# A change to a kernel

A Trainium2 kernel in raw Bass. Each change is traced through the code before it is run; then its result is given, and at the end why.

## The inputs

From the reference program:

~~~python
kernel_name = 'mk_adaln_d1_jaxref_r4_8d4f0b'
~~~

The reference program's inputs, by name, type and shape:

~~~text
L0_attn_x: float32 [8, 512, 256]
L0_attn_Wq: float32 [256, 256]
L0_attn_bq: float32 [256]
L0_attn_Wk: float32 [256, 256]
L0_attn_bk: float32 [256]
L0_attn_Wv: float32 [256, 256]
L0_attn_bv: float32 [256]
L0_attn_Wo: float32 [256, 256]
L0_attn_bo: float32 [256]
L0_ffn_weight: float32 [256, 256]
L0_ffn_bias: float32 [256]
L0_c: float32 [8, 256]
L0_wmod: float32 [256, 1536]
~~~

## The kernel

This version passes the check below. Parts that the changes do not touch are left out, as marked.

~~~python
from contextlib import ExitStack
import concourse.bass as bass
from concourse import mybir
ALU = mybir.AluOpType
ACT = mybir.ActivationFunctionType
F32 = mybir.dt.float32
F32R = mybir.dt.float32r
BF16 = mybir.dt.bfloat16
F8 = mybir.dt.float8e4
AX_X = mybir.AxisListType.X
P = 128
HEADS = 16
# ... lines 13 to 18 left out
def adaln_block(nc, x, wq, bq, wk, bk, wv, bv, wo, bo, wf, bf, cond, wmod, out):
    B, L, D = x.shape
    NT = L // P
    NC = D // P
# ... lines 23 to 26 left out
    MODS = wmod.shape[1] // D
    assert P % DH == 0 and L == 512 and D == 256
    OFFS = [0]
    while 2 * max(OFFS[-1], 1) < L or OFFS[-1] == 0:
        OFFS.append(max(1, 2 * OFFS[-1]))
    NO = len(OFFS)
# ... lines 33 to 37 left out
    SHIFTED = [n for n in range(NO) if 0 < OFFS[n] < P]
# ... lines 39 to 42 left out
    GA, GB, CB, SB = range(4)
    NROWS = 4
    NSPLIT = 3
    NX1 = 3
    rows_dram = nc.dram_tensor("mod_rows", [B, NROWS, D], F32, kind="Internal")
    cols_dram = nc.dram_tensor("mod_cols", [B, P, 2 * NC], F32, kind="Internal")
    bias_dram = nc.dram_tensor("gated_biases", [B, NSPLIT, 2, D], BF16, kind="Internal")
    v_dram = nc.dram_tensor("v_rows", [2, P + L, D], F32, kind="Internal")
    bq_dram = nc.dram_tensor("q_bias_rows", [1, NSPLIT, D], BF16, kind="Internal")
    with ExitStack() as ctx:
        def sb(name, shape, dt=F32):
            return ctx.enter_context(nc.sbuf_tensor(name, shape, dt))
        def sem(name):
            return ctx.enter_context(nc.semaphore(name))
        ps01, ps23, ps45, ps67 = (ctx.enter_context(nc.psum_tensor(f"ps{i}", [P, 2, 512], F32)) for i in range(4))
        ident = sb("ident", [P, P])
# ... lines 59 to 62 left out
        ones3 = sb("ones3", [NSPLIT, L], BF16)
        w_raw = sb("w_raw", [P, 5, NC, D])
        wT = sb("wT", [P, 5, NC, D])
# ... lines 66 to 68 left out
        bias_q = sb("bias_q", [NSPLIT, D], BF16)
        wf_amax = sb("wf_amax", [P, NC * NB])
        wf_scale = sb("wf_scale", [P, NC * NB])
        wf_inv = sb("wf_inv", [P, NC * NB])
# ... lines 73 to 80 stand in the diff
        cols8 = sb("cols8", [P, B, 2 * NC])
        row_ga = sb("row_ga", [P, 1, D])
# ... lines 83 to 85 left out
        x_in = sb("x_in", [P, NT, D])
        x_norm = sb("x_norm", [P, NT, D])
        dump = sb("dump", [P, NT, D])
        hT = sb("hT", [P, NC, L])
        kT = sb("kT", [P, 2, NC, L])
# ... lines 91 to 94 left out
        v_shift = sb("v_shift", [P, len(SHIFTED), NT, D])
        v_mean = sb("v_mean", [P, NC])
        attnT = w_raw[:, 0:2, :, :].rearrange("p a c k -> p (a c k)").rearrange("p (c l) -> p c l", l=L)
        sum1, negmean1, sq1, var1, rstd1, shift1 = (sb(nm, [P, NT]) for nm in
                                                    ("sum1", "negmean1", "sq1", "var1", "rstd1", "shift1"))
        sum2, negmean2, sq2, var2, rstd2, shift2 = (sb(nm, [P, NT]) for nm in
# ... lines 101 to 103 left out
        prod = sb("prod", [P, NO, NC, L])
# ... lines 105 to 114 left out
        scores = ps67[:, :, :].rearrange("p k (t c) -> p (k t) c", c=TCOL)[:, :, 0:NS * HEADS].rearrange(
            "p t (s h) -> p t s h", h=HEADS)
        wo_g = sb("wo_g", [P, NC, D])
        wf_g = sb("wf_g", [P, NC, D])
# ... lines 119 to 125 stand in the diff
        q8 = sb("q8", [P, NT * D], F8)
        xd = zq[:, :].rearrange("p (t c) -> p t c", c=D)
        xdT = w_raw[:, 2:4, :, :].rearrange("p a c k -> p (a c k)").rearrange("p (c l) -> p c l", l=L)
        outb = sb("outb", [P, NT, D])
        cond_sb, cond_e, cond_r, silu = (h2[0:B, i, :] for i in range(NT))
        brow = zq[0:B, 0:2 * D].rearrange("b (i c) -> b i c", c=D)
        bq_row, bq_rest = (zq[0:1, i * D:i * D + D] for i in (2, 3))
        sgn, mag = outb[0:B, 0:2, :], outb[0:B, 2:4, :]
# ... lines 134 to 140 left out
        s_brow = sem("bias_rows_loaded")
        s_w_in = [sem(f"{nm}_loaded") for nm in ("wq", "wk", "wv", "wo", "wf")]
        s_wmod = [sem(f"wmod_{nm}_loaded") for nm in ("columns", "rows")]
        s_spill = sem("modulation_spilled")
        s_const = sem("constants_made")
        s_cset = sem("setup_dve_step")
        s_aset = sem("setup_act_step")
        s_pset = sem("setup_pe_step")
        s_wTe = sem("weights_transposed")
        s_split = sem("gated_biases_split")
        s_xin = sem("x_in_loaded")
# ... lines 152 to 157 left out
        s_xres = sem("x_res_loaded")
        s_out = sem("out_stored")
        s_ln1 = sem("layer_norm1_act_step")
        s_ln1d = sem("layer_norm1_dve_step")
        s_var1 = sem("layer_norm1_variance_ready")
        s_rs1 = sem("layer_norm1_pool_step")
        s_ln2 = sem("layer_norm2_act_step")
        s_ln2d = sem("layer_norm2_dve_step")
        s_var2 = sem("layer_norm2_variance_ready")
# ... lines 167 to 169 left out
        s_hT = sem("hT_ready")
        s_q = sem("q_in_psum")
        s_kp = sem("k_in_psum")
        s_k = sem("k_ready")
# ... lines 174 to 176 left out
        s_v = sem("v_ready")
        s_vpad = sem("v_rows_padded")
        s_vout = sem("v_rows_spilled")
        s_shift = [sem(f"v_shifted_by_{OFFS[n]}") for n in SHIFTED]
        s_prod = sem("qk_products_ready")
# ... lines 182 to 187 left out
        s_d = sem("scores_less_max")
# ... lines 189 to 212 left out
        CONST_SUM = 6 + 4 * NC
        CONST_ALL = CONST_SUM + NO + 1
        SETUP_COLS, SETUP_MOD, SETUP_ROWS, SETUP_WF = 6, 7, 14, 20
        NBQ, NGATED = 5, 5
        NLN1, NRS1, NLN2, NLN2D, NRS2 = 3, 2, 3, 3, 2
        NPOST = 3
        NSM = 5
        TILE = [(t // 2, (t % 2) * D) for t in range(NT)]
        LAST = B - 1
        STEPS = range(-3, LAST)
        TAIL = LAST - 3
# ... lines 224 to 236 left out
        def modulate(engine, ops, b):
            engine.wait_ge(s_rowm, 16 * b + 16)
            engine.wait_ge(s_x1n, b + 1)
            ops.tensor_tensor(x1_norm[:, :, :], x1_norm[:, :, :], rows_mod[:, 0:1, :].broadcast_to([P, NT, D]),
                              ALU.mult).then_inc(s_mod, 1)
# ... lines 242 to 244 left out
            ops.tensor_tensor(h2[:, :, :], x1_norm[:, :, :], rows_mod[:, 1:2, :].broadcast_to([P, NT, D]),
                              ALU.add).then_inc(s_h2, 1)
        block = ctx.enter_context(nc.Block())
        @block.sync
# ... lines 249 to 275 stand in the diff
                sp.wait_ge(s_xnorm, b)
                sp.dma_start(x_in[:, :, :], tokens(x[b])).then_inc(s_xin, 16)
            def load_cols(b):
                sp.wait_ge(s_hT, NC * b)
                sp.dma_start(cols[:, :], cols_dram.ap()[b]).then_inc(s_cols, 16)
            def load_rows_mod(b):
                if b > 0:
                    sp.wait_ge(s_h2, b)
                sp.dma_start(rows_mod[:, :, :], rows_dram.ap()[b, CB:SB + 1].partition_broadcast(P)).then_inc(s_rowm, 16)
            def load_row_gb(b):
                if b > 0:
                    sp.wait_ge(s_wfg, b)
                sp.dma_start(row_gb[:, :, :], rows_dram.ap()[b, GB:GB + 1].partition_broadcast(P)).then_inc(s_rowgb, 16)
            def load_row_ga(b):
                if b > 0:
                    sp.wait_ge(s_wog, b)
                sp.dma_start(row_ga[:, :, :], rows_dram.ap()[b, GA:GA + 1].partition_broadcast(P)).then_inc(s_rowga, 16)
            def load_bias_att(b):
                if b > 0:
                    sp.wait_ge(s_yp, b)
                sp.dma_start(bias_att[:, :], bias_dram.ap()[b, :, 0]).then_inc(s_batt, 16)
            def load_bias_ffn(b):
                if b > 0:
                    sp.wait_ge(s_ffp, 2 * b)
                sp.dma_start(bias_ffn[:, :], bias_dram.ap()[b, :, 1]).then_inc(s_bffn, 16)
            def load_x_res(b):
                sp.wait_ge(s_x1, b)
                sp.dma_start(x_res[:, :, :], tokens(x[b])).then_inc(s_xres, 16)
            def spill_v(b):
                sp.wait_ge(s_v, NC * (b + 1))
                sp.dma_start(tokens(v_dram.ap()[b % 2, P:]), v_base[:, b % 2, :, :]).then_inc(s_vout, 16)
                sp.wait_ge(s_vout, 16 * b + 16)
            def shift_v(b, n):
                i = SHIFTED.index(n)
                if b > 0:
                    sp.wait_ge(s_pv, NO * (b - 1) + n + 1)
                first = P - OFFS[n]
                sp.dma_start(v_shift[:, i, :, :],
                             tokens(v_dram.ap()[b % 2, first:first + L])).then_inc(s_shift[i], 16)
            def store(b):
                sp.wait_ge(s_outb, 2 * b + 2)
                sp.dma_start(tokens(out[b]), outb[:, :, :]).then_inc(s_out, 16)
            def store_last(half_):
                sp.wait_ge(s_outb, 2 * LAST + half_ + 1)
                t = slice(2 * half_, 2 * half_ + 2)
                sp.dma_start(tokens(out[LAST])[:, t, :], outb[:, t, :]).then_inc(s_out, 16)
            sp.wait_ge(s_cset, SETUP_COLS)
            sp.dma_start(cols_dram.ap().rearrange("b p k -> p b k"), cols8[:, :, :]).then_inc(s_spill, 16)
# ... lines 324 to 349 stand in the diff
                if has(b - 2):
                    load_rows_mod(b - 1)
                if has(b - 3):
                    load_row_gb(b - 2)
                spill_v(b + 1)
                shift_v(b + 1, 1)
                shift_v(b + 1, 2)
                if has(b + 3):
                    load_cols(b + 3)
                shift_v(b + 1, 3)
                if has(b - 1):
# ... lines 361 to 372 stand in the diff
            load_row_gb(LAST - 2)
            load_bias_att(LAST)
            load_x_res(LAST)
            load_bias_ffn(LAST - 2)
            store(LAST - 3)
            load_row_gb(LAST - 1)
# ... lines 379 to 386 left out
            sp.wait_ge(s_out, 16 * (B + 1))
        @block.gpsimd
        def _(pool):
            nc.gpsimd.memset(ident[:, :], 0.0).then_inc(s_const, 1)
            pool.wait_ge(s_const, 1)
# ... lines 392 to 426 left out
            def gate_projection(b):
                pool.wait_ge(s_rowga, 16 * b + 16)
                if b == 0:
                    pool.wait_ge(s_wTe, 4)
                else:
                    pool.wait_ge(s_yp, b)
                nc.gpsimd.tensor_tensor(wo_g[:, :, :], wT[:, 3, :, :],
                                        row_ga[:, :, :].broadcast_to([P, NC, D]), ALU.mult).then_inc(s_wog, 1)
# ... lines 435 to 442 left out
            def rstd_before(b):
# ... lines 444 to 446 left out
                nc.gpsimd.tensor_tensor(rstd1[:, :], var1[:, :], minus_half[:, :], ALU.pow).then_inc(s_rs1, 1)
                pool.wait_ge(s_rs1, NRS1 * b + 1)
                nc.gpsimd.tensor_tensor(shift1[:, :], negmean1[:, :], rstd1[:, :], ALU.mult).then_inc(s_rs1, 1)
            def rstd_after(b):
                pool.wait_ge(s_var2, b + 1)
                nc.gpsimd.tensor_tensor(rstd2[:, :], var2[:, :], minus_half[:, :], ALU.pow).then_inc(s_rs2, 1)
                pool.wait_ge(s_rs2, NRS2 * b + 1)
                nc.gpsimd.tensor_tensor(shift2[:, :], negmean2[:, :], rstd2[:, :], ALU.mult).then_inc(s_rs2, 1)
            def add(b, n):
# ... lines 456 to 459 left out
                dst = pv_buf[:, b % 2, t:NT, :]
                nc.gpsimd.tensor_tensor(dst, dst, ring(b, n)[:, t:NT, :], ALU.add).then_inc(s_add, 1)
            def add_last(n):
                pool.wait_ge(s_pv, NO * LAST + n + 1)
                if n > LAST_POOL[0]:
                    pool.wait_ge(s_add, NADD * LAST + LAST_POOL.index(n))
# ... lines 466 to 473 stand in the diff
                    gate_ffn(b - 3)
                if has(b):
                    add(b, 1)
                    add(b, 2)
                    add(b, 3)
                    add(b, 4)
# ... lines 480 to 486 stand in the diff
                    rstd_after(b - 1)
                if has(b):
                    add(b, 7)
                    add(b, 8)
                    add(b, 9)
# ... lines 492 to 504 left out
        def _(pe):
            pe.wait_ge(s_const, 3)
            pe.wait_ge(s_cset, 3)
# ... lines 508 to 521 stand in the diff
                if i == 3:
                    pe.wait_ge(s_wTe, 3)
                if i == 4:
                    pe.wait_ge(s_cset, SETUP_WF)
                    pe.wait_ge(s_x1, 1)
                ps = (ps01, ps67, ps45, ps45, ps67)[i]
                for k in range(NC):
                    for c in range(NC):
                        mm = nc.tensor.transpose(ps[:, k, P * c:P * c + P], w_raw[:, i, c, P * k:P * k + P],
                                                 ident[:, :])
                mm.then_inc(s_pset, 1)
            weight_transposes(1)
# ... lines 534 to 572 stand in the diff
                    pe.wait_ge(s_const, 6)
# ... lines 574 to 584 stand in the diff
                if b == 0:
                    pe.wait_ge(s_wTe, 3)
                    pe.wait_ge(s_k, NC)
                else:
                    pe.wait_ge(s_s, 2 * b)
                    pe.wait_ge(s_k, NC * (b + 1))
                for k2 in (1, 0):
                    for t in (2 * k2, 2 * k2 + 1):
                        col = TILE[t][1]
                        for k in range(NC):
                            mm = nc.tensor.matmul(ps23[:, k2, col:col + D], h_cen[:, k, P * t:P * t + P],
                                                  wT[:, 2, k, :], start=(t % 2 == 0 and k == 0),
                                                  stop=(t % 2 == 1 and k == NC - 1), skip_group_check=True)
                    mm.then_inc(s_vp, 1)
            def v_means(b):
                pe.wait_ge(s_hT, NC * (b + 1))
                if b == LAST:
                    pe.wait_ge(s_x1, LAST)
                else:
                    pe.wait_ge(s_d, b + 2)
                if has(b - 2) and b + 1 < LAST:
                    pe.wait_ge(s_xdT, b - 1)
                for c in range(NC):
                    for k in range(NC):
                        mm = nc.tensor.matmul(ps67[:, 0, c:c + 1], wT[:, 2, k, P * c:P * c + P],
                                              h_sum[:, b % 4, k:k + 1], start=(k == 0), stop=(k == NC - 1))
                mm.then_inc(s_vmp, 1)
            def attention_transposes(b):
# ... lines 613 to 617 left out
                for t in range(NT):
                    for c in range(NC):
                        mm = nc.tensor.transpose(ps67[:, c, P * t:P * t + P], pv_buf[:, b % 2, t, P * c:P * c + P],
                                                 ident[:, :])
                mm.then_inc(s_attp, 1)
            def head_sums(b, which):
                pe.wait_ge(s_prod, NO * b + max(SETS[which]) + 1)
# ... lines 625 to 631 stand in the diff
                if which < 2:
                    for c in range(NC):
                        for g, n in enumerate(SETS[which]):
                            mm = nc.tensor.matmul(ps23[32 * g:32 * g + 32, 1, :], sel_sum[:, which, c, :],
                                                  prod[:, n, c, :], start=(c == 0 and which == 0),
# ... lines 637 to 643 stand in the diff
                    for c in range(NC):
                        for i, n in enumerate(SETS[which]):
                            g = 2 * c + i
                            mm = nc.tensor.matmul(ps23[32 * g:32 * g + 32, 0, :], sel_sum[:, 0, c, :],
                                                  prod[:, n, c, :], start=True, stop=True, skip_group_check=True)
                if which:
# ... lines 650 to 659 stand in the diff
                    pe.wait_ge(s_x1, b - 1)
                if has(b - 4):
                    pe.wait_ge(s_outb, 2 * (b - 3))
                for t in range(NT):
                    col = TCOL * (t % 2)
                    nc.tensor.transpose(ps67[:, t // 2, col:col + P], s_sb[:, P * t:P * t + P], ident[:, :])
                for t in range(NT):
                    col = TCOL * (t % 2) + P
                    mm = nc.tensor.matmul(ps67[:, t // 2, col:col + P // 2], s2_sb[:, P * t:P * t + P], fold[:, :],
                                          start=True, stop=True, skip_group_check=True)
                mm.then_inc(s_T, 1)
            def project(b):
# ... lines 672 to 677 left out
                for t in range(NT):
                    k2, col = TILE[t]
                    for k in range(NC):
                        mm = nc.tensor.matmul(ps67[:, k2, col:col + D], attnT[:, k, P * t:P * t + P],
                                              wo_g[:, k, :], start=False, stop=(t % 2 == 1 and k == NC - 1))
                mm.then_inc(s_yp, 1)
            def xd_transposes(b):
# ... lines 685 to 692 left out
                for t in range(NT):
                    for c in range(NC):
                        mm = nc.tensor.transpose(ps[:, c, P * t:P * t + P], xd[:, t, P * c:P * c + P], ident[:, :])
                mm.then_inc(s_xdTp, 1)
            def ffn(b, half_):
                ps = ps67 if b < TAIL else ps23
                if half_ == 0:
# ... lines 700 to 703 left out
                    else:
                        pe.wait_ge(s_s, 2 * B)
# ... lines 706 to 709 left out
                for t in (2 * half_, 2 * half_ + 1):
                    col = TILE[t][1]
                    for k in range(NC):
                        mm = nc.tensor.matmul(ps[:, half_, col:col + D], xdT[:, k, P * t:P * t + P], wf_g[:, k, :],
                                              start=False, stop=(t % 2 == 1 and k == NC - 1))
# ... lines 715 to 723 stand in the diff
                if pre:
                    v_rows(b + 1)
# ... lines 726 to 728 left out
                if ahead:
                    h_transposes(b + 2, 1)
# ... lines 731 to 740 stand in the diff
                if pre:
                    head_sums(b + 1, 0)
# ... lines 743 to 745 left out
                if pre:
# ... lines 747 to 771 left out
        def _(act):
            act.wait_ge(s_cond, 16)
            nc.scalar.activation(cond_e[:, :], cond_sb[:, :], ACT.Exp, scale=-1.0).then_inc(s_aset, 1)
            act.wait_ge(s_pset, 1)
# ... lines 776 to 782 stand in the diff
                for t in range(NT):
                    ins = nc.scalar.activation(dst[:, t, :], src[:, t, :], ACT.Identity,
                                               scale=rstd[:, t:t + 1], bias=shift[:, t:t + 1])
                ins.then_inc(done, 1)
            def sums_before(b):
                act.wait_ge(s_xin, 16 * b + 16)
                for t in range(NT):
# ... lines 790 to 804 stand in the diff
                if b > 0:
                    act.wait_ge(s_hTp, b)
                norm(x_in, x_norm, rstd1, shift1, s_xnorm)
            def sums_after(b):
                act.wait_ge(s_x1, b + 1)
                for t in range(NT):
                    ins = nc.scalar.activation(dump[:, t, :], x1[:, b % NX1, t, :], ACT.Identity,
                                               accum_out=sum2[:, t:t + 1])
                ins.then_inc(s_ln2, 1)
            def squares_after(b):
# ... lines 815 to 817 left out
                nc.scalar.activation(negmean2[:, :], sum2[:, :], ACT.Copy, scale=-1.0 / D).then_inc(s_ln2, 1)
                act.wait_ge(s_ln2, NLN2 * b + 2)
                for t in range(NT):
                    ins = nc.scalar.activation(dump[:, t, :], x1[:, b % NX1, t, :], ACT.Square,
                                               bias=negmean2[:, t:t + 1], accum_out=sq2[:, t:t + 1])
                ins.then_inc(s_ln2, 1)
                act.wait_ge(s_ln2, NLN2 * b + 3)
                nc.scalar.activation(var2[:, :], sq2[:, :], ACT.Copy, scale=1.0 / D, bias=LN_EPS).then_inc(s_var2, 1)
# ... lines 826 to 830 left out
            def h_modulated(b, c):
                act.wait_ge(s_hTp, NC * (b + 1) - c)
                if b == 0:
                    act.wait_ge(s_cset, SETUP_COLS)
                    mod_cols = cols8[:, 0, :]
                else:
                    act.wait_ge(s_cols, 16 * b)
# ... lines 838 to 844 stand in the diff
                act.wait_ge(s_hT, NC * (b + 1))
                if b > 0:
                    act.wait_ge(s_vp, NC * b)
                    act.wait_ge(s_hcen, b)
                nc.scalar.activation(h_off[:, :], h_sum[:, b % 4, :], ACT.Copy, scale=-1.0 / L).then_inc(s_hoff, 1)
                act.wait_ge(s_hoff, b + 1)
                for c in range(NC):
                    ins = nc.scalar.activation(h_cen[:, c, :], hT[:, c, :], ACT.Identity, bias=h_off[:, c:c + 1])
                ins.then_inc(s_hcen, 1)
            def evacuate_k(b, j):
                act.wait_ge(s_kp, NC * (b + 1) - j)
                if b > 1:
                    act.wait_ge(s_prod, NO * (b - 1))
                nc.scalar.activation(kT[:, b % 2, j, :], ps23[:, j, :], ACT.Identity,
                                     bias=bias_cols[:, j:j + 1]).then_inc(s_k, 1)
# ... lines 860 to 866 left out
            def evacuate_attention(b):
# ... lines 868 to 878 left out
                for c in range(NC):
                    ins = nc.scalar.activation(attnT[:, c, :], ps67[:, c, :], ACT.Identity, bias=v_mean[:, c:c + 1])
                ins.then_inc(s_att, 1)
            def evacuate_xd(b):
# ... lines 883 to 885 left out
                ps = ps67 if b < TAIL else ps01
                for c in range(NC):
                    ins = nc.scalar.activation(xdT[:, c, :], ps[:, c, :], ACT.Copy)
                ins.then_inc(s_xdT, 1)
            def quantised(b):
                act.wait_ge(s_const, 3)
# ... lines 892 to 894 left out
                nc.scalar.activation(q8[:, :], zq[:, :], ACT.Identity, bias=tie[:, 0:1],
                                     saturate=False).then_inc(s_q8, 1)
            def exps(b):
                act.wait_ge(s_max, b + 1)
                nc.scalar.activation(em[:, :, :], mx0[:, :, :], ACT.Exp, scale=-INV_SCALE).then_inc(s_em, 1)
                act.wait_ge(s_d, b + 1)
# ... lines 901 to 922 stand in the diff
                if has(b - 3):
                    quantised(b - 3)
                if main:
                    exps(b)
                if b == 0:
                    evacuate_k(1, 1)
# ... lines 929 to 949 left out
                if b == 1:
                    evacuate_weight(4)
# ... lines 952 to 954 left out
                if b >= 0:
                    act.wait_ge(s_T, b + 1)
# ... lines 957 to 962 stand in the diff
            exps(LAST)
            evacuate_xd(LAST - 3)
# ... lines 965 to 977 left out
        def _(dve):
            def chain(s, per, b):
                k = [0]
                def link(ins):
                    k[0] += 1
# ... lines 983 to 990 stand in the diff
                nc.vector.tensor_tensor(mean2[:, :], stats2[:, :, 1], stats2[:, :, 4], ALU.add)
                nc.vector.tensor_tensor(diff2[:, :], stats2[:, :, 1], stats2[:, :, 4], ALU.subtract)
                link(nc.vector.tensor_tensor(var[:, :], stats2[:, :, 2], stats2[:, :, 5], ALU.add))
                nc.vector.tensor_scalar(negmean[:, :], mean2[:, :], -0.5, None, ALU.mult)
                nc.vector.tensor_scalar(var[:, :], var[:, :], 1.0 / D, LN_EPS, ALU.mult, ALU.add)
                link(nc.vector.scalar_tensor_tensor(out=diff2[:, :], in0=diff2[:, :], scalar=0.25, in1=diff2[:, :],
                                                    op0=ALU.mult, op1=ALU.mult))
                nc.vector.tensor_tensor(var[:, :], var[:, :], diff2[:, :], ALU.add).then_inc(done, 1)
                assert k[0] == NLN2D
            link, k = chain(s_cset, 0, 0)
            dve.wait_ge(s_aset, 1)
# ... lines 1002 to 1007 stand in the diff
            linkq(nc.vector.tensor_tensor(bq_rest[:, :], bq_row[:, :], bq_split[:, 0, :], ALU.subtract))
            linkq(nc.vector.tensor_copy(bq_split[:, 1, :], bq_rest[:, :]))
# ... lines 1010 to 1021 stand in the diff
            assert k[0] == SETUP_COLS
# ... lines 1023 to 1038 stand in the diff
                link(nc.vector.tensor_tensor(gated8[:, :, :], rows8[:, GA:GB + 1, :], brow[:, :, :], ALU.mult))
                assert k[0] == SETUP_ROWS
            def setup_ffn_weight():
                link, k = chain(s_cset, 0, 0)
                k[0] = SETUP_ROWS
                dve.wait_ge(s_w_in[4], 16)
                dve.wait_ge(s_const, 3)
                wf_b = w_raw[:, 4, :, :].rearrange("p c (g k) -> p (c g) k", k=BLOCK)
                wf_qb = wf_q[:, :].rearrange("p (g k) -> p g k", k=BLOCK)
                link(nc.vector.tensor_reduce(wf_amax[:, :], wf_b, AX_X, ALU.max, apply_absolute_value=True))
                link(nc.vector.tensor_scalar(wf_scale[:, :], wf_amax[:, :], TO_E4M3 / FP6_MAX, TO_E4M3 * MX_EPS,
                                             ALU.mult, ALU.max))
                link(nc.vector.reciprocal(wf_inv[:, :], wf_scale[:, :]))
                link(nc.vector.tensor_tensor(wf_b, wf_b, over(wf_inv[:, :], BLOCK), ALU.mult))
                link(nc.vector.tensor_scalar(wf_q[:, :], w_raw[:, 4, :, :].rearrange("p c k -> p (c k)"), TIE_DOWN,
# ... lines 1054 to 1062 stand in the diff
                o = OFFS[n]
                nc.vector.tensor_tensor(prod[:, n, :, o:L], ps01[:, :, o:L], kT[:, b % 2, :, 0:L - o],
                                        ALU.mult).then_inc(s_prod, 1)
            def residual(b):
                dve.wait_ge(s_yp, b + 1)
                dve.wait_ge(s_xres, 16 * b + 16)
                nc.vector.tensor_tensor(x1[:, b % NX1], by_token(ps67), x_res[:, :, :], ALU.add).then_inc(s_x1, 1)
            def block_maxima(b):
                link, k = chain(s_post, NPOST, b)
# ... lines 1072 to 1123 left out
            def pv_product(b, n):
# ... lines 1125 to 1141 left out
                else:
                    if NADD * b + n > NRING:
                        dve.wait_ge(s_add, NADD * b + n - NRING)
                    dst = ring(b, n)
# ... lines 1146 to 1152 left out
                nc.vector.tensor_tensor(dst[:, t:NT, :].rearrange("p t (h e) -> p t h e", e=DH),
                                        v_n.rearrange("p t (h e) -> p t h e", e=DH), weights,
                                        ALU.mult).then_inc(s_pv, 1)
            def add_last(n):
# ... lines 1157 to 1161 left out
                dst = pv_buf[:, LAST % 2, t:NT, :]
                nc.vector.tensor_tensor(dst, dst, ring(LAST, n)[:, t:NT, :], ALU.add).then_inc(s_addl, 1)
            def merge_last():
                dve.wait_ge(s_addl, len(LAST_DVE))
# ... lines 1166 to 1172 stand in the diff
                        for n in ns:
                            qk_product(b + 1, n)
# ... lines 1175 to 1210 left out
                pv(7)
                pv(8)
# ... lines 1213 to 1219 stand in the diff
            softmax_weights(LAST)
            pv_product(LAST, 0)
# ... lines 1222 to 1242 left out
            block_maxima(LAST - 1)
            quantise(LAST - 1)
# ... lines 1245 to 1251 stand in the diff
            modulate(dve, nc.vector, LAST)
            block_maxima(LAST)
# ... lines 1254 to 1275 left out
~~~

## The check

Each version is built for the chip and then run in the instruction-level simulator with its race detector on. The run must end, and the outputs must be finite and agree with the reference within bounds. A version can fail by a data race, a semaphore race, a deadlock, NaN or inf, wrong values, a read of memory that it has not written, or a refusal by the build. The simulator fills memory that was never written with NaN and refuses most reads of bytes that still belong to an earlier tile.

## Change 1, to the kernel above

~~~diff
--- before.py
+++ after.py
@@ -73,8 +73,9 @@
         wf_q = sb("wf_q", [P, NC * D], F8)
         siluT = sb("siluT", [P, NC, B])
         pv_buf = sb("pv_buf", [P, RING + NRING, NT, D])
-        wmod_sb = pv_buf[:, 0:3, :, :].rearrange("p a t c -> p (a t c)").rearrange("p (k n) -> p k n", k=NC)
-        mod = pv_buf[0:B, 3:5, :, :].rearrange("p a t c -> p (a t c)")[:, 0:MODS * D].rearrange("b (m n) -> b m n", n=D)
+        n_cols, n_rows = 2 * D, (MODS - 2) * D
+        wmod_cols = pv_buf[:, 0, :, :].rearrange("p t c -> p (t c)").rearrange("p (k n) -> p k n", k=NC)
+        mod_cols = pv_buf[0:B, 1, 0:2, :]
         split8 = sb("split8", [B, NSPLIT, 2, D], BF16)
         bias_att = sb("bias_att", [NSPLIT, D], BF16)
         bias_ffn = sb("bias_ffn", [NSPLIT, D], BF16)
@@ -119,7 +120,9 @@
         x_res = sb("x_res", [P, NT, D])
         x1 = sb("x1", [P, NX1, NT, D])
         rows8 = x1[0:B, NX1 - 1, :, :]
+        wmod_rows = x1[:, 0:2, :, :].rearrange("p a t c -> p (a t c)").rearrange("p (k n) -> p k n", k=NC)
         x1_norm = sb("x1_norm", [P, NT, D])
+        mod_rows = x1_norm[0:B, :, :]
         h2 = sb("h2", [P, NT, D])
         mx_scale = sb("mx_scale", [P, NT * NB])
         zq = sb("zq", [P, NT * D])
@@ -249,27 +252,30 @@
         def _(sp):
             def tokens(ap):
                 return ap.rearrange("(t p) c -> p t c", p=P)
+            sp.dma_start(x_in[:, :, :], tokens(x[0])).then_inc(s_xin, 16)
             sp.dma_start(cond_sb[:, :], cond).then_inc(s_cond, 16)
             sp.dma_start(bq_row[:, :], bq.rearrange("(o c) -> o c", o=1)).then_inc(s_bqrow, 16)
             for i, bias in enumerate((bk, bv)):
                 sp.dma_start(bias_rows[NC * i:NC * i + NC, :], bias.rearrange("(c p) -> c p", p=P)).then_inc(s_small, 16)
             wmod_v = wmod.rearrange("(k p) n -> p k n", p=P)
-            n_cols = 2 * D
-            sp.dma_start(wmod_sb[:, :, 0:n_cols], wmod_v[:, :, 0:n_cols]).then_inc(s_wmod[0], 16)
-            sp.dma_start(x_in[:, :, :], tokens(x[0])).then_inc(s_xin, 16)
+            sp.dma_start(wmod_cols[:, :, :], wmod_v[:, :, 0:n_cols]).then_inc(s_wmod[0], 16)
             def weight(i):
                 v = (wq, wk, wv, wo, wf)[i]
                 sp.dma_start(w_raw[:, i, :, :], v.rearrange("(c p) k -> p c k", p=P)).then_inc(s_w_in[i], 16)
             for i in (1, 0, 2):
                 weight(i)
-            sp.dma_start(wmod_sb[:, :, n_cols:], wmod_v[:, :, n_cols:]).then_inc(s_wmod[1], 16)
             sp.wait_ge(s_bqs, NBQ)
             sp.dma_start(bq_dram.ap(), bq_split[:, :, :]).then_inc(s_bqout, 16)
             weight(3)
-            weight(4)
-            sp.dma_start(brow[:, 0, :], bo.partition_broadcast(B)).then_inc(s_brow, 16)
-            sp.dma_start(brow[:, 1, :], bf.partition_broadcast(B)).then_inc(s_brow, 16)
-            sp.dma_start(x_res[:, :, :], tokens(x[0])).then_inc(s_xres, 16)
+            sp.wait_ge(s_const, CONST_ALL)
+            for i in range(2):
+                sp.dma_start(v_dram.ap()[i, 0:P], v_shift[:, 0, 0, :]).then_inc(s_vpad, 16)
+            def load_rest():
+                weight(4)
+                sp.dma_start(wmod_rows[:, :, :], wmod_v[:, :, n_cols:]).then_inc(s_wmod[1], 16)
+                sp.dma_start(brow[:, 0, :], bo.partition_broadcast(B)).then_inc(s_brow, 16)
+                sp.dma_start(brow[:, 1, :], bf.partition_broadcast(B)).then_inc(s_brow, 16)
+                sp.dma_start(x_res[:, :, :], tokens(x[0])).then_inc(s_xres, 16)
             sp.wait_ge(s_bqout, 16)
             sp.dma_start(bias_q[:, :], bq_dram.ap()[0]).then_inc(s_bq, 16)
             def load_x(b):
@@ -324,26 +330,27 @@
             load_x(1)
             sp.wait_ge(s_spill, 16)
             sp.dma_start(cols[:, :], cols_dram.ap()[1]).then_inc(s_cols, 16)
+            load_rest()
             load_x(2)
+            sp.wait_ge(s_vpad, 32)
+            spill_v(0)
+            for n in SHIFTED[:4]:
+                shift_v(0, n)
             load_cols(2)
-            sp.wait_ge(s_const, CONST_ALL)
-            for i in range(2):
-                sp.dma_start(v_dram.ap()[i, 0:P], v_shift[:, 0, 0, :]).then_inc(s_vpad, 16)
-            spill_v(0)
-            sp.wait_ge(s_vpad, 32)
-            for n in SHIFTED:
+            for n in SHIFTED[4:]:
                 shift_v(0, n)
-            sp.wait_ge(s_cset, SETUP_ROWS)
-            sp.dma_start(rows_dram.ap(), rows8[:, :, :]).then_inc(s_spill, 16)
-            sp.wait_ge(s_spill, 32)
-            load_row_ga(0)
-            load_rows_mod(0)
-            load_row_gb(0)
-            sp.wait_ge(s_split, NGATED)
-            sp.dma_start(bias_dram.ap(), split8[:, :, :, :]).then_inc(s_spill, 16)
-            sp.wait_ge(s_spill, 48)
-            load_bias_att(0)
-            load_bias_ffn(0)
+            def spill_rows():
+                sp.wait_ge(s_cset, SETUP_ROWS)
+                sp.dma_start(rows_dram.ap(), rows8[:, :, :]).then_inc(s_spill, 16)
+                sp.wait_ge(s_spill, 32)
+                load_row_ga(0)
+                load_rows_mod(0)
+                load_row_gb(0)
+                sp.wait_ge(s_split, NGATED)
+                sp.dma_start(bias_dram.ap(), split8[:, :, :, :]).then_inc(s_spill, 16)
+                sp.wait_ge(s_spill, 48)
+                load_bias_att(0)
+                load_bias_ffn(0)
             for b in range(LAST):
                 if has(b + 3):
                     load_x(b + 3)
@@ -361,12 +368,16 @@
                     load_bias_att(b)
                     load_x_res(b)
                 shift_v(b + 1, 4)
-                load_row_ga(b + 1)
+                if b > 0:
+                    load_row_ga(b + 1)
                 shift_v(b + 1, 5)
                 shift_v(b + 1, 6)
                 if has(b - 3):
                     load_bias_ffn(b - 2)
                 shift_v(b + 1, 7)
+                if b == 0:
+                    spill_rows()
+                    load_row_ga(1)
                 if has(b - 3):
                     store(b - 3)
             load_rows_mod(LAST - 1)
@@ -466,8 +477,9 @@
                 dst = pv_buf[:, 1 - LAST % 2]
                 nc.gpsimd.tensor_tensor(dst, dst, ring(LAST, n), ALU.add).then_inc(s_add, 1)
             for b in STEPS:
-                if b == 0:
+                if b == 1:
                     split_gated_biases()
+                    gate_projection(0)
                 if has(b - 2) and b - 2 != LAST:
                     modulate(pool, nc.gpsimd, b - 2)
                 if has(b - 3):
@@ -480,7 +492,8 @@
                 if has(b + 3):
                     rstd_before(b + 3)
                 if has(b):
-                    gate_projection(b)
+                    if b > 0:
+                        gate_projection(b)
                     add(b, 5)
                     add(b, 6)
                 if has(b - 1):
@@ -508,14 +521,14 @@
             for k in range(NC):
                 mm = nc.tensor.transpose(ps23[:, 0, B * k:B * k + B], silu[:, P * k:P * k + P], ident[0:B, 0:B])
             mm.then_inc(s_pset, 1)
-            def modulation(dst, j):
+            def modulation(dst, w, j):
                 for k in range(NC):
-                    mm = nc.tensor.matmul(dst, siluT[:, k, :], wmod_sb[:, k, 512 * j:512 * j + 512],
+                    mm = nc.tensor.matmul(dst, siluT[:, k, :], w[:, k, 512 * j:512 * j + 512],
                                           start=(k == 0), stop=(k == NC - 1))
                 return mm
             pe.wait_ge(s_aset, 2)
             pe.wait_ge(s_wmod[0], 16)
-            modulation(ps45[0:B, 0, :], 0).then_inc(s_pset, 1)
+            modulation(ps45[0:B, 0, :], wmod_cols, 0).then_inc(s_pset, 1)
             def weight_transposes(i):
                 if i < 4:
                     pe.wait_ge(s_w_in[i], 16)
@@ -534,39 +547,42 @@
             weight_transposes(0)
             pe.wait_ge(s_cset, 5)
             for j in range(2 * NC):
-                mm = nc.tensor.transpose(ps23[:, 1, B * j:B * j + B], mod[:, j // NC, P * (j % NC):P * (j % NC) + P],
+                mm = nc.tensor.transpose(ps23[:, 1, B * j:B * j + B], mod_cols[:, j // NC, P * (j % NC):P * (j % NC) + P],
                                          ident[0:B, 0:B])
             pe.wait_ge(s_small, 32)
             mm = nc.tensor.transpose(ps23[:, 1, 64:64 + 2 * NC], bias_rows[:, :], ident[0:2 * NC, 0:2 * NC])
             mm.then_inc(s_pset, 1)
             def other_modulation():
                 pe.wait_ge(s_wmod[1], 16)
-                pe.wait_ge(s_wTe, 2)
-                modulation(ps67[0:B, 0, :], 1)
-                modulation(ps67[0:B, 1, :], 2).then_inc(s_pset, 1)
+                pe.wait_ge(s_d, 1)
+                modulation(ps67[0:B, 0, :], wmod_rows, 0)
+                modulation(ps67[0:B, 1, :], wmod_rows, 1).then_inc(s_pset, 1)
             weight_transposes(2)
             def h_transposes(b, c):
                 if c == 1:
                     pe.wait_ge(s_xnorm, b + 1)
                 if b == 0:
                     pe.wait_ge(s_cset, SETUP_COLS)
+                elif b == 1:
+                    pe.wait_ge(s_wTe, 3)
                 else:
                     pe.wait_ge(s_v, NC * b - c)
+                ps = ps45 if b == 1 else ps23
                 for t in range(NT):
-                    mm = nc.tensor.transpose(ps23[:, c, P * t:P * t + P], x_norm[:, t, P * c:P * c + P], ident[:, :])
+                    mm = nc.tensor.transpose(ps[:, c, P * t:P * t + P], x_norm[:, t, P * c:P * c + P], ident[:, :])
                 mm.then_inc(s_hTp, 1)
             def k_rows(b, j):
                 if j == 1:
-                    pe.wait_ge(s_hT, NC * (b + 1))
                     if b == 0:
                         pe.wait_ge(s_wTe, 1)
                     if b == 1:
                         pe.wait_ge(s_s, 2)
-                for k in range(NC):
+                for k in (1, 0):
+                    pe.wait_ge(s_hT, NC * (b + 1) - k)
                     mm = nc.tensor.matmul(ps23[:, j, :], wT[:, 1, k, P * j:P * j + P], hT[:, k, :],
-                                          start=(k == 0), stop=(k == NC - 1))
+                                          start=(k == 1), stop=(k == 0))
                 mm.then_inc(s_kp, 1)
-            def q_rows(b):
+            def q_rows(b, j):
                 if b == 0:
                     pe.wait_ge(s_wTe, 2)
                     pe.wait_ge(s_bq, 16)
@@ -574,11 +590,10 @@
                 else:
                     pe.wait_ge(s_prod, NO * b)
                 pe.wait_ge(s_hT, NC * (b + 1))
-                for j in range(NC):
-                    nc.tensor.matmul(ps01[:, j, :], bias_q[:, P * j:P * j + P], ones3[:, :], start=True, stop=False)
-                    for k in range(NC):
-                        mm = nc.tensor.matmul(ps01[:, j, :], wT[:, 0, k, P * j:P * j + P], hT[:, k, :],
-                                              start=False, stop=(k == NC - 1))
+                nc.tensor.matmul(ps01[:, j, :], bias_q[:, P * j:P * j + P], ones3[:, :], start=True, stop=False)
+                for k in range(NC):
+                    mm = nc.tensor.matmul(ps01[:, j, :], wT[:, 0, k, P * j:P * j + P], hT[:, k, :],
+                                          start=False, stop=(k == NC - 1))
                 mm.then_inc(s_q, 1)
             def v_rows(b):
                 pe.wait_ge(s_hcen, b + 1)
@@ -625,7 +640,7 @@
                 if which == 0:
                     if b == 0:
                         pe.wait_ge(s_const, CONST_ALL)
-                        pe.wait_ge(s_hT, NC + 1)
+                        pe.wait_ge(s_v, 1)
                     else:
                         pe.wait_ge(s_k, min(NC * (b + 1) + 1, NC * B))
                         pe.wait_ge(s_v, NC * b + 1)
@@ -637,7 +652,7 @@
                                                   stop=(c == NC - 1 and which == 1), skip_group_check=True)
                 else:
                     if b == 0:
-                        pe.wait_ge(s_hT, 2 * NC)
+                        pe.wait_ge(s_v, NC)
                     else:
                         pe.wait_ge(s_k, NC * upto(b + 2))
                         pe.wait_ge(s_v, NC * (b + 1))
@@ -650,10 +665,10 @@
                     mm.then_inc(s_sp, 1)
             def scores_by_token(b):
                 pe.wait_ge(s_s, 2 * b + 2)
-                if b == 0:
+                if b > 0:
+                    pe.wait_ge(s_d, b)
+                if b == 1:
                     pe.wait_ge(s_cset, SETUP_MOD)
-                else:
-                    pe.wait_ge(s_d, b)
                 if b == 2:
                     pe.wait_ge(s_wTe, 5)
                 if has(b - 2):
@@ -715,9 +730,10 @@
                 mm.then_inc(s_ffp, 1)
             for b in STEPS:
                 main, pre, ahead, post = has(b), has(b + 1), has(b + 2), has(b - 3)
-                if pre:
-                    q_rows(b + 1)
-                if b == -1:
+                if pre and b >= 0:
+                    q_rows(b + 1, 0)
+                    q_rows(b + 1, 1)
+                if b == 0:
                     other_modulation()
                 if post:
                     xd_transposes(b - 3)
@@ -731,10 +747,16 @@
                     h_transposes(b + 2, 0)
                 if has(b - 1):
                     project(b - 1)
-                if ahead and b != -1:
+                if b == -2:
+                    k_rows(0, 1)
+                    q_rows(0, 1)
+                    k_rows(0, 0)
+                    q_rows(0, 0)
+                if ahead and b >= 0:
                     k_rows(b + 2, 1)
                     k_rows(b + 2, 0)
                 if b == -1:
+                    pe.wait_ge(s_hT, 2 * NC)
                     weight_transposes(3)
                 if b == 1:
                     weight_transposes(4)
@@ -776,7 +798,7 @@
             nc.scalar.activation(siluT[:, :, :], ps23[:, 0, 0:NC * B].rearrange("p (k b) -> p k b", b=B),
                                  ACT.Copy).then_inc(s_aset, 1)
             def evacuate_weight(i):
-                act.wait_ge(s_pset, (4, 3, 6, 8, 9)[i])
+                act.wait_ge(s_pset, (4, 3, 6, 7, 9)[i])
                 ps = (ps01, ps67, ps45, ps45, ps67)[i]
                 nc.scalar.activation(wT[:, i, :, :], ps[:, :, 0:D], ACT.Copy).then_inc(s_wTe, 1)
             def norm(src, dst, rstd, shift, done):
@@ -790,15 +812,15 @@
                     ins = nc.scalar.activation(dump[:, t, :], x_in[:, t, :], ACT.Identity, accum_out=sum1[:, t:t + 1])
                 ins.then_inc(s_ln1, 1)
             def squares_before(b):
-                act.wait_ge(s_ln1, NLN1 * (b - 1) + 1)
+                act.wait_ge(s_ln1, NLN1 * (b - 3) + 1)
                 act.wait_ge(s_rs1, NRS1 * b)
                 nc.scalar.activation(negmean1[:, :], sum1[:, :], ACT.Copy, scale=-1.0 / D).then_inc(s_ln1, 1)
-                act.wait_ge(s_ln1, NLN1 * (b - 1) + 2)
+                act.wait_ge(s_ln1, NLN1 * (b - 3) + 2)
                 for t in range(NT):
                     ins = nc.scalar.activation(dump[:, t, :], x_in[:, t, :], ACT.Square, bias=negmean1[:, t:t + 1],
                                                accum_out=sq1[:, t:t + 1])
                 ins.then_inc(s_ln1, 1)
-                act.wait_ge(s_ln1, NLN1 * (b - 1) + 3)
+                act.wait_ge(s_ln1, NLN1 * (b - 3) + 3)
                 nc.scalar.activation(var1[:, :], sq1[:, :], ACT.Copy, scale=1.0 / D, bias=LN_EPS).then_inc(s_var1, 1)
             def norm_before(b):
                 act.wait_ge(s_rs1, NRS1 * (b + 1))
@@ -838,7 +860,8 @@
                     mod_cols = cols
                 if has(b - 4):
                     act.wait_ge(s_vmp, b - 3)
-                nc.scalar.activation(hT[:, c, :], ps23[:, c, :], ACT.Identity, scale=mod_cols[:, NC + c:NC + c + 1],
+                ps = ps45 if b == 1 else ps23
+                nc.scalar.activation(hT[:, c, :], ps[:, c, :], ACT.Identity, scale=mod_cols[:, NC + c:NC + c + 1],
                                      bias=mod_cols[:, c:c + 1],
                                      accum_out=h_sum[:, b % 4, c:c + 1]).then_inc(s_hT, 1)
             def centre_h(b):
@@ -901,22 +924,17 @@
                 nc.scalar.activation(w, d[:, :, :, :], ACT.Exp, scale=INV_SCALE).then_inc(s_e, 1)
             norm_before(0)
             evacuate_weight(1)
-            evacuate_weight(0)
             h_modulated(0, 1)
             h_modulated(0, 0)
+            evacuate_weight(0)
+            evacuate_k(0, 1)
             evacuate_weight(2)
-            evacuate_k(0, 1)
+            centre_h(0)
             evacuate_k(0, 0)
-            centre_h(0)
-            sums_before(1)
-            squares_before(1)
             norm_before(1)
             evacuate_v(0)
             h_modulated(1, 1)
             h_modulated(1, 0)
-            centre_h(1)
-            sums_before(2)
-            squares_before(2)
             evacuate_weight(3)
             for b in range(-1, LAST):
                 main, ahead, norm1 = has(b), has(b + 2) and b >= 0, has(b + 3) and b >= 0
@@ -957,6 +975,8 @@
                 nc.scalar.activation(s_sb[:, :], ps23[:, 1, :], ACT.Copy).then_inc(s_s, 1)
                 act.wait_ge(s_sp, 2 * (b + 1) + 2)
                 nc.scalar.activation(s2_sb[:, :], ps23[:, 0, :], ACT.Copy).then_inc(s_s, 1)
+                if b == -1:
+                    centre_h(1)
                 if has(b - 1):
                     norm_after(b - 1)
             quantised(LAST - 3)
@@ -983,8 +1003,8 @@
                     ins.then_inc(s, 1)
                     dve.wait_ge(s, per * b + k[0])
                 return link, k
-            def variance(src, negmean, var, step, done):
-                link, k = chain(step, 0, 0)
+            def variance(i, src, negmean, var, step, done):
+                link, k = chain(step, NLN2D, i)
                 for t in range(NT):
                     nc.vector.bn_stats(stats2[:, t, :], src[:, t, :])
                 link(nc.vector.engine_nop())
@@ -1002,6 +1022,12 @@
             link(nc.vector.tensor_scalar(cond_e[:, :], cond_e[:, :], 1.0, None, ALU.add))
             link(nc.vector.reciprocal(cond_r[:, :], cond_e[:, :]))
             link(nc.vector.tensor_tensor(silu[:, :], cond_sb[:, :], cond_r[:, :], ALU.mult))
+            def variance_before(b):
+                dve.wait_ge(s_xin, 16 * b + 16)
+                if b > 0:
+                    dve.wait_ge(s_rs1, NRS1 * b)
+                variance(b, x_in, negmean1, var1, s_ln1d, s_var1)
+            variance_before(0)
             linkq, kq = chain(s_bqs, 0, 0)
             dve.wait_ge(s_bqrow, 16)
             linkq(nc.vector.tensor_copy(bq_split[:, 0, :], bq_row[:, :]))
@@ -1010,12 +1036,9 @@
             linkq(nc.vector.tensor_tensor(bq_rest[:, :], bq_rest[:, :], bq_split[:, 1, :], ALU.subtract))
             linkq(nc.vector.tensor_copy(bq_split[:, 2, :], bq_rest[:, :]))
             assert kq[0] == NBQ
-            dve.wait_ge(s_xin, 16)
-            variance(x_in, negmean1, var1, s_ln1d, s_var1)
             dve.wait_ge(s_pset, 2)
-            mod_flat = mod[:, :, :].rearrange("b m n -> b (m n)")
-            link(nc.vector.tensor_copy(mod_flat[:, 0:2 * D], ps45[0:B, 0, :]))
-            link(nc.vector.tensor_scalar(mod[:, 1, :], mod[:, 1, :], 1.0, None, ALU.add))
+            link(nc.vector.tensor_copy(mod_cols[:, :, :], ps45[0:B, 0, :].rearrange("b (m n) -> b m n", n=D)))
+            link(nc.vector.tensor_scalar(mod_cols[:, 1, :], mod_cols[:, 1, :], 1.0, None, ALU.add))
             dve.wait_ge(s_pset, 5)
             nc.vector.tensor_copy(bias_cols[:, :], ps23[:, 1, 64:64 + 2 * NC])
             link(nc.vector.tensor_copy(cols8[:, :, :], ps23[:, 1, 0:2 * NC * B].rearrange("p (j b) -> p b j", b=B)))
@@ -1023,16 +1046,16 @@
             def setup_rows():
                 link, k = chain(s_cset, 0, 0)
                 k[0] = SETUP_COLS
-                dve.wait_ge(s_pset, 7)
-                link(nc.vector.tensor_copy(mod_flat[:, 2 * D:], ps67[0:B, :, :].rearrange("b k n -> b (k n)")))
+                dve.wait_ge(s_pset, 8)
+                link(nc.vector.tensor_copy(mod_rows.rearrange("b m n -> b (m n)"), ps67[0:B, :, :].rearrange("b k n -> b (k n)")))
                 assert k[0] == SETUP_MOD
-                for i, m in enumerate((2, 5)):
-                    nc.vector.tensor_scalar(sgn[:, i, :], mod[:, m, :], 0.0, 2.0, ALU.is_ge, ALU.mult)
-                    link(nc.vector.tensor_scalar(mag[:, i, :], mod[:, m, :], -1.0, None, ALU.mult))
-                    link(nc.vector.scalar_tensor_tensor(out=mag[:, i, :], in0=mod[:, m, :], scalar=0.25,
+                for i, m in enumerate((0, 3)):
+                    nc.vector.tensor_scalar(sgn[:, i, :], mod_rows[:, m, :], 0.0, 2.0, ALU.is_ge, ALU.mult)
+                    link(nc.vector.tensor_scalar(mag[:, i, :], mod_rows[:, m, :], -1.0, None, ALU.mult))
+                    link(nc.vector.scalar_tensor_tensor(out=mag[:, i, :], in0=mod_rows[:, m, :], scalar=0.25,
                                                         in1=mag[:, i, :], op0=ALU.max, op1=ALU.max))
-                nc.vector.tensor_scalar(rows8[:, CB, :], mod[:, 4, :], 1.0, None, ALU.add)
-                link(nc.vector.tensor_copy(rows8[:, SB, :], mod[:, 3, :]))
+                nc.vector.tensor_scalar(rows8[:, CB, :], mod_rows[:, 2, :], 1.0, None, ALU.add)
+                link(nc.vector.tensor_copy(rows8[:, SB, :], mod_rows[:, 1, :]))
                 link(nc.vector.scalar_tensor_tensor(out=rows8[:, GA:GB + 1, :], in0=sgn[:, :, :], scalar=-1.0,
                                                     in1=mag[:, :, :], op0=ALU.add, op1=ALU.mult))
                 dve.wait_ge(s_brow, 32)
@@ -1054,9 +1077,16 @@
                                              None, ALU.add, saturate=False))
                 link(nc.vector.tensor_tensor(wf_b, wf_qb, over(wf_scale[:, :], BLOCK), ALU.mult))
                 assert k[0] == SETUP_WF
+            def first_qk_products(c):
+                dve.wait_ge(s_q, 2 - c)
+                dve.wait_ge(s_k, 2 - c)
+                for n, o in enumerate(OFFS):
+                    ins = nc.vector.tensor_tensor(prod[:, n, c, o:L], ps01[:, c, o:L], kT[:, 0, c, 0:L - o], ALU.mult)
+                    if c == 0:
+                        ins.then_inc(s_prod, 1)
             def qk_product(b, n):
                 if n == 0:
-                    dve.wait_ge(s_q, b + 1)
+                    dve.wait_ge(s_q, NC * (b + 1))
                     dve.wait_ge(s_k, NC * (b + 1))
                     if b > 0:
                         dve.wait_ge(s_sp, 2 * b)
@@ -1166,7 +1196,11 @@
                 dve.wait_ge(s_add, NADD * LAST + len(LAST_POOL))
                 dst = pv_buf[:, LAST % 2]
                 nc.vector.tensor_tensor(dst, dst, pv_buf[:, 1 - LAST % 2], ALU.add).then_inc(s_addl, 1)
-            for b in STEPS:
+            variance_before(1)
+            first_qk_products(1)
+            first_qk_products(0)
+            variance_before(2)
+            for b in range(LAST):
                 main, pre = has(b), has(b + 1)
                 def qk(*ns):
                     if pre:
@@ -1213,7 +1247,7 @@
                 pv(9)
                 if has(b - 2):
                     quantise(b - 2)
-                if b == -1:
+                if b == 0:
                     setup_rows()
             softmax_max(LAST)
             dequantise(LAST - 3)
@@ -1245,7 +1279,7 @@
             residual(LAST)
             dve.wait_ge(s_x1, B)
             dve.wait_ge(s_rs2, NRS2 * LAST)
-            variance(x1[:, LAST % NX1], negmean2, var2, s_ln2d, s_var2)
+            variance(0, x1[:, LAST % NX1], negmean2, var2, s_ln2d, s_var2)
             dequantise(LAST - 1)
             result(LAST - 2, 0)
             result(LAST - 2, 1)
~~~

### Trace

1. Inventory, in diff order.
- `wmod_cols` takes `pv_buf` slot 0 and `mod_cols` slot 1. `wmod_rows` takes `x1` slots 0 and 1, `mod_rows` takes `x1_norm[0:B]`.
- SP: x[0] is loaded first, padding rows go early, and `load_rest()` follows the column spill. `spill_v(0)` and four shifts precede `load_cols(2)`; `spill_rows()` moves to the end of step 0.
- Pool: `split_gated_biases` and `gate_projection(0)` move to step 1.
- PE: `modulation` gets an operand; `other_modulation` moves to step 0. `h_transposes(1)` uses ps45, `k_rows` runs k=1 then 0, `q_rows` is split by j, and head-sum and score waits change.
- ACT: prologue reordered, `centre_h(1)` later, `s_ln1` bases shifted by 3, `s_pset` table 7 for weight 3.
- DVE: `variance(i, ...)`, `variance_before(0..2)`, `first_qk_products`, loop from 0, `setup_rows` at the end of step 0.

2. Shapes. With D=256, NC=2, NT=4 a slot holds 1024 floats. `wmod_cols` is 2×512=1024. `wmod_rows` is 2×1024=2048, two slots. `mod_rows` is 4×256 from ps67's 2×512. Old indices 2,3,4,5 become 0,1,2,3, matching `(0, 3)`, CB from 2 and SB from 1. Each modulation matmul is 512 columns, one bank. No new allocation.

3. Do the borrowed bytes survive? `wmod_cols` is read by PE before `s_pset` 2 and `mod_cols` before 5; DVE waits for both before any pv product. `wmod_rows` is read before `s_pset` 8; `setup_rows` waits for 8 before DVE can run `residual(0)` in a later step. `rows8` is x1 slot 2, first rewritten by `residual(2)`. `mod_rows` is read on DVE before `residual(0)`, and ACT's `norm_after(0)` needs x1 after that. These lifetimes hold.

4. `s_pset` counts: silu 1, columns 2, weight 1 is 3, weight 0 is 4, column transposes 5, weight 2 is 6, weight 3 is 7 (step -1), other modulation 8 (step 0), weight 4 is 9. The table `(4, 3, 6, 7, 9)` and `dve.wait_ge(s_pset, 8)` agree.

5. Layer norm sums. DVE makes variance 0, 1, 2 with three links each; `per * b + k[0]` gives 3i+1..3. `variance_before(1)` waits `s_rs1` 2, so Pool has read `var1` and `negmean1`. ACT's first `squares_before` is b=3: base 3·0, waits 1, 2, 3, and `s_rs1` 6 holds it behind Pool's last read. `load_x(1)` waits `s_xnorm` 1, which follows variance 0.

6. First QK products. PE order at step -2: transposes of h(0), k(0,1), q(0,1), k(0,0), q(0,0). `k_rows(0,1)` writes ps23 bank 1 after `s_hT` 1, when ACT has evacuated c=1 from that bank; `start=(k == 1)` matches the reversed order. `k_rows(0,0)` waits `s_hT` 2 before bank 0. DVE c=1 waits `s_q` 1, `s_k` 1; c=0 waits 2, 2. Only c=0 increments `s_prod`, giving NO=10. Steady trips wait `s_q` NC(b+1): 4 for b=1, 16 for b=7. PE writes ps01 bank 0 while DVE reads bank 1, so no collision.

7. Can h(1) overwrite hT too soon? `h_modulated(1,1)` waits `s_hTp` 3, raised by a PE transpose issued after q(0,0). The Trainium skill's TensorE page says matmuls complete in program order, so q and k reads of hT are over. ACT's own `centre_h(0)` raises `s_hcen` 1, which PE awaits in `v_rows(0)` before that transpose, so the wait for `s_hTp` 3 covers its read of hT too. `centre_h(1)` waits `s_vp` 2 for h_cen and stands in step -1, before h(2) is made.

8. Banks of h(1). ps45 was weight 2, drained at `s_wTe` 3, which `h_transposes(1)` awaits. Weight 3 uses ps45 again behind `s_hT` 4. ps23 now holds v(0); `head_sums(0)` awaits `s_v` 1 for bank 1 and 2 for bank 0, the order in which `v_rows` emits k2=1, then 0. `v_rows(0)` itself waits for both k evacuations. No open bank remains.

9. ps67. `scores_by_token(0)` follows the weight evacuations (wTe 3 was waited). `other_modulation` waits `s_d` 1, after DVE subtracted from scores(0). `scores_by_token(1)` waits `s_cset` 7, after DVE copied the modulation out. Could that deadlock? DVE's `setup_rows` at the end of step 0 itself needs PE's start of step 0, `s_wmod[1]` and `s_brow`, and the two loads are issued before the SP loop. The maximum of scores(1) appears to belong to DVE step 1, since `softmax_max(LAST)` follows the loop; no printed line makes step 0 need it.

10. SP chain. `load_x(2)` needs `s_xnorm` 2, reached through variance 1. `spill_v(0)` needs `s_v` 2; `load_cols(2)` needs `s_hT` 4, and neither depends on later SP work. In step 0 `shift_v(1,7)` needs pv(0,7), then `spill_rows` needs SETUP_ROWS, made after pv(0,9). Products 8 and 9 use no SP load still to come. Then `s_split` needs Pool step 1, whose split stands before `gate_projection(0)`; row_ga(0) is already issued. `load_row_ga(1)` waits `s_wog` 1, which follows. The chain is acyclic.

11. Padding: `v_shift` slot 0 is read by two DMAs to v_dram and `s_vpad` 32 is awaited before `shift_v(0, 1)` overwrites it. The skill's DMA page says only the full count proves completion; 32 is the full total of the two.

12. Split temporaries and `gated8` have left-out definitions. Pool's split precedes gate(0), hence project(0), x1(0) and everything following it, so late users of borrowed norm buffers stay behind it. The call site of `setup_ffn_weight` is left out too: it must come after `setup_rows`, as its count starts at SETUP_ROWS. PE wants weight 4 in step 1, which fits a call in step 1, but the line is not printed.

13. Weighing: no printed line yields a race, bad count or cycle. The riskiest new access is `wmod_rows` over x1 with ps67 borrowed mid-pipeline; `pe.wait_ge(s_d, 1)`, `dve.wait_ge(s_pset, 8)` and the SETUP_MOD wait close it. The residual risk is the unseen ffn setup call, which would hang if it preceded the rows. The forecast is a pass.

Verdict before the run: it passes the check (chance of passing: 77 in 100).

### Result

The version passed the check. It also gave the right result on a Trainium2 chip.

## Why change 1 passed

A near version deadlocked:

~~~text
DeadlockException: Deadlock detected!
simulate(): machine quiescent with 33 timeline(s) still parked — deadlock:
  core 0 I-1919: parked on SemWait { wait: SyncWait { sync_type: semaphore, id: 118, ant_name: Some("setup_pe_step"), wait_mode: sem_ge_imm, wait_value: Some(8), wait_reg: None }, receive_overhead_ns: 8 }
  core 0 I-2658: parked on SemWait { wait: SyncWait { sync_type: semaphore, id: 160, ant_name: Some("scores_by_token"), wait_mode: sem_ge_imm, wait_value: Some(1), wait_reg: None }, receive_overhead_ns: 11 }
[cut]
~~~

From that version to this one:

~~~diff
--- before.py
+++ after.py
@@ -799,5 +799,5 @@
                                  ACT.Copy).then_inc(s_aset, 1)
             def evacuate_weight(i):
-                act.wait_ge(s_pset, (4, 3, 6, 8, 9)[i])
+                act.wait_ge(s_pset, (4, 3, 6, 7, 9)[i])
                 ps = (ps01, ps67, ps45, ps45, ps67)[i]
                 nc.scalar.activation(wT[:, i, :, :], ps[:, :, 0:D], ACT.Copy).then_inc(s_wTe, 1)
@@ -1047,5 +1047,5 @@
                 link, k = chain(s_cset, 0, 0)
                 k[0] = SETUP_COLS
-                dve.wait_ge(s_pset, 7)
+                dve.wait_ge(s_pset, 8)
                 link(nc.vector.tensor_copy(mod_rows.rearrange("b m n -> b (m n)"), ps67[0:B, :, :].rearrange("b k n -> b (k n)")))
                 assert k[0] == SETUP_MOD
~~~

The easiest place to break was the reordered `setup_pe_step` count. Weight 3 is still transposed in step -1. `other_modulation()` has moved from step -1 to step 0 and waits `pe.wait_ge(s_d, 1)`. PE therefore raises `s_pset` to 7 with weight 3 and to 8 with the modulation. These counts come from the code, and `(4, 3, 6, 7, 9)` and `dve.wait_ge(s_pset, 8)` match them.

The near version kept 8 for weight 3 on ACT. Its message shows one instruction parked on `setup_pe_step` at 8 and another on `scores_by_token` at 1. The first is that ACT wait, since it is the only printed wait for 8 in that version: DVE's stood at 7. The cycle follows. `evacuate_weight(3)` stands before the ACT loop, so the score copies that raise `s_s` never run. `scores_by_token(0)` waits `s_s` 2, so `s_T` stays 0 and DVE never raises `s_d`. PE then never issues the modulation that gives 8.

The other differing line, DVE's wait at 7, would already be met by weight 3 and would no longer cover the modulation matmuls into ps67. That effect was not run by itself. In this version the wait at 8 covers them. `pe.wait_ge(s_d, 1)` keeps the modulation off scores still in use, and the SETUP_MOD wait keeps `scores_by_token(1)` off the modulation until DVE has copied it.

The trace in hindsight. Step 4 decided it: it counted weight 3 as 7 and the other modulation as 8, and matched both waits, exactly the lines in which the near version differs. Step 9 added the ps67 handover and the absence of a cycle, though it did not follow ACT's place in that chain. Two details are loose, and neither touches the verdict. Step 1 says that the `s_ln1` bases shifted by 3, but they moved from `b - 1` to `b - 3`, which is 2 batches. Step 6 says that `k_rows(0,0)` waits `s_hT` 2 before bank 0, but its first matmul, k=1, stands behind its own wait for 1 only; the wait for 2 that protects bank 0 was made earlier on PE, in `k_rows(0,1)` and `q_rows(0,1)`. Step 9 inferred the placement of the scores maximum, and step 12 left open the split temporaries and the call of `setup_ffn_weight`; those rested on left-out lines. The pass settles that the run ends without a reported race, and the chip gave the right result.

To carry over. When a setup stage is moved past another on an in-order engine, recount every value of their shared semaphore, and check that each waiter's value is raised before anything that depends on the waiter's later instructions.
